# A change to a kernel

A Trainium2 kernel in raw Bass. Each change is traced through the code before it is run; then its result is given, and at the end why.

## The inputs

From the reference program:

~~~python
kernel_name = 'mk_cond_resid_d4_seqx_r2_3b558b'
~~~

The reference program's inputs, by name, type and shape:

~~~text
x: float32 [32, 128, 512]
itok_B_0_2: int32 [32]
itok_B_0_6: int32 [32]
condB_zX: float32 [32]
condB_zY: float32 [32]
condB_zR: float32 [32]
itok_B_0_7: int32 [32]
L0_cond_W1: float32 [512, 128]
L0_cond_b1: float32 [128]
L0_cond_v: float32 [128]
L1_cond_down_w: float32 [8, 512, 128]
L1_cond_down_b: float32 [8, 128]
L1_cond_up_w: float32 [8, 128, 512]
L1_cond_up_b: float32 [8, 512]
L1_cond_ln_g: float32 [8, 512]
L1_cond_ln_b: float32 [8, 512]
L3_cond_W1: float32 [512, 2048]
L3_cond_b1: float32 [2048]
L3_cond_W2: float32 [2048, 384]
L3_cond_b2: float32 [384]
L3_cond_We: float32 [8, 2048, 128]
L3_cond_be: float32 [8, 128]
~~~

## The kernel

This version passes the check below. Parts that the changes do not touch are left out, as marked.

~~~python
from contextlib import ExitStack
import concourse.bass as bass
from concourse import mybir
F32 = mybir.dt.float32
F32R = mybir.dt.float32r
I32 = mybir.dt.int32
BF16 = mybir.dt.bfloat16
ALU = mybir.AluOpType
ACT = mybir.ActivationFunctionType
AX = mybir.AxisListType
P = 128
NSEQ = 32
D = 512
DC = D // P
NPAIR = NSEQ // 2
TOK = 2 * P
HID = 2048
HC = HID // P
SH = 384
EX = 128
NPROF = 8
NEXP = 8
NEG = -1e30
# ... lines 24 to 38 stand in the diff
        def psum(name, shape):
            return ctx.enter_context(nc.psum_tensor(name, shape, F32))
        def sem(name):
            return ctx.enter_context(nc.semaphore(name))
        w1_hi = sb("w1_hi", [P, HC, DC, P], F32R)
# ... lines 44 to 65 stand in the diff
        ub_sb = sb("ub_sb", [P, D])
        lng_sb = sb("lng_sb", [P, D])
        lnb_sb = sb("lnb_sb", [P, D])
# ... lines 69 to 91 stand in the diff
        cnt = sb("cnt", [P, NSEQ])
        rows = sb("rows", [P, 2])
        half = sb("half", [P, 1])
# ... lines 95 to 97 left out
        rden = sb("rden", [P, 2])
# ... lines 99 to 104 stand in the diff
        sc = psum("sc", [P, 2, TOK])
        small = psum("small", [P, 4, P])
        turn = psum("turn", [P, DC, P])
        wide = psum("wide", [P, D])
# ... lines 109 to 115 stand in the diff
        w_in = [sem("w_in0"), sem("w_in1")]
        e_in = [sem(f"e_in{i}") for i in range(ESLOTS)]
        w1_hi_made, w1_lo_made = sem("w1_hi_made"), sem("w1_lo_made")
        w2_hi_made, w2_lo_made = sem("w2_hi_made"), sem("w2_lo_made")
        e_hi_made, e_lo_made = sem("e_hi_made"), sem("e_lo_made")
        xT_in, x_in = sem("xT_in"), sem("x_in")
        dw_in, uw_in = sem("dw_in"), sem("uw_in")
        ub_in, lnb_in, lng_in = sem("ub_in"), sem("lnb_in"), sem("lng_in")
        be_in = sem("be_in")
# ... lines 125 to 138 stand in the diff
        h_done, gelu_made = sem("h_done"), sem("gelu_made")
# ... lines 140 to 146 stand in the diff
            def index(row, k):
                return nc.sync.value_load(idx[0:1, row, bass.ds(k, 1)], min_val=0, max_val=7)
            def load_xT(s):
# ... lines 150 to 164 stand in the diff
            def load_biases(e, k):
                need(sp, xb_made, 2 * k)
                sp.dma_start(ub_sb[:, :], every(ub, e)).then_inc(ub_in, 16)
                sp.dma_start(lnb_sb[:, :], every(lnb, e)).then_inc(lnb_in, 16)
            def load_gain(e, k):
                need(sp, scaled_made, k)
                sp.dma_start(lng_sb[:, :], every(lng, e)).then_inc(lng_in, 16)
            def load_expert_bias(es, p):
                need(sp, res_made, 4 * p)
                for j in range(2):
                    sp.dma_start(be_sb[:, j, :], every(be, es[j])).then_inc(be_in, 16)
            def load_weights(w, es):
# ... lines 177 to 183 stand in the diff
                sp.dma_start(st[:, W1C + EX:W1C + EX + SH], w2[rows_, :]).then_inc(w_in[w % 2], 16)
                for j in range(2):
                    at = W1C + j * (EX + SH)
                    sp.dma_start(st[:, at:at + EX],
                                 we[bass.ds(es[j], 1), rows_, :].rearrange("a p n -> p (a n)")).then_inc(w_in[w % 2], 16)
            def load_experts(p, c, es):
                slot = c % ESLOTS
                if isinstance(p, int) and p == 1 and c < ESLOTS:
                    sp.wait_ge(w1_lo_made, HC)
                    sp.wait_ge(w2_lo_made, HC)
                else:
                    sp.wait_ge(e_lo_made, EPER * (p - 1) + c - ESLOTS + 1)
                for j in range(2):
                    sp.dma_start(estage[:, slot, :, j, :],
                                 we[bass.ds(es[j], 1), 2 * c * P:2 * (c + 1) * P, :].rearrange(
                                     "a (h p) n -> p (a h) n", p=P)).then_inc(e_in[slot], 16)
            def store(p):
                for j in range(2):
                    sp.wait_ge(sum_made, 4 * p + 2 * j + 2)
                    sp.dma_start(out[bass.ds(2 * p + j, 1)].rearrange("a p n -> p (a n)"), res[:, j, :]).then_inc(stored, 16)
            def step(p, front, mlp):
                s = p + 1
                more = front and not (isinstance(s, int) and s == NPAIR - 1)
                if mlp:
                    es = [index(1, 2 * p + j) for j in range(2)]
                if mlp and front:
                    es_next = [index(1, 2 * s + j) for j in range(2)]
                if front:
# ... lines 212 to 275 stand in the diff
            with nc.sync.Fori(1, NPAIR - 2) as p:
# ... lines 277 to 280 left out
            sp.wait_ge(stored, 16 * NSEQ)
        @block.gpsimd
        def _(pool):
            def fill(tile, value):
                pool.memset(tile, value).then_inc(masks_made, 1)
# ... lines 286 to 292 stand in the diff
                pool.affine_select(out=tile, in_=tile, compare_op=op, fill=value, base=base,
                                   pattern=[[step_f, n]], channel_multiplier=step_p).then_inc(masks_made, 1)
# ... lines 295 to 341 stand in the diff
                step(p, True, True)
            step(NPAIR - 1, False, True)
        @block.scalar
# ... lines 345 to 355 stand in the diff
                s = p + 1
                first = isinstance(p, int) and p == 0
                for t in range(HC):
                    if mlp:
                        n = HC * p + t
                        act.wait_ge(h_done, n + 1)
                        act.activation(h_slot(t), h_slot(t), ACT.Gelu, bias=b1_sb[:, t:t + 1]).then_inc(gelu_made, 1)
# ... lines 363 to 369 stand in the diff
                        for j in range(2):
                            act.activation(prob[:, j, :], prob[:, j, :], ACT.Exp, bias=nmax[:, j:j + 1],
# ... lines 372 to 395 stand in the diff
                        c = t // 2 + 1
                        if c < EPER and not first:
                            split_experts_hi(p, c)
                        if c == EPER and front:
                            split_experts_hi(p + 1, 0)
# ... lines 401 to 408 stand in the diff
                step(p, True, True)
            step(NPAIR - 1, False, True)
        @block.vector
        def _(dve):
            made = [0]
            def table(ins):
                made[0] += 1
# ... lines 416 to 430 stand in the diff
                table(dve.tensor_scalar(nzr[:, :], cnt[:, :], 0.0, None, ALU.is_equal))
                table(dve.tensor_scalar(qb[:, :], cnt[:, :], 1.0, None, ALU.is_equal))
                table(dve.tensor_tensor(cnt[:, :], nzr[:, :], qb[:, :], ALU.add))
# ... lines 434 to 450 stand in the diff
                                  experts_of(w2e_hi, c).bitcast(F32), ALU.subtract).then_inc(e_lo_made, 1)
            def add_residual(p):
                dve.wait_ge(out_done, HC * (p + 1))
                need(dve, res_made, 4 * (p + 1))
                for j, cols, at in ((0, slice(0, SH), EX), (0, slice(SH, D), 0), (1, slice(0, SH), 0), (1, slice(SH, D), SH)):
                    dve.tensor_tensor(res[:, j, cols], acc[j][:, at:at + cols.stop - cols.start], res[:, j, cols],
                                      ALU.add).then_inc(sum_made, 1)
            def step(p, front, mlp):
                s = p + 1
                first = isinstance(p, int) and p == 0
                for t in range(HC):
# ... lines 462 to 475 left out
                    if mlp:
# ... lines 477 to 482 left out
                        dve.tensor_tensor(h_lo[:, t % 2, :], h_slot(t), h_hi[:, t % 2, :].bitcast(F32),
                                          ALU.subtract).then_inc(h_lo_made, 1)
                    if front and t == 1:
                        need(dve, sc_done, s + 1)
                        need(dve, pen_made, 6 * (s + 1))
                        dve.tensor_tensor(prob[:, :, :], sc[:, 1, :].rearrange("p (j n) -> p j n", j=2), prob[:, :, :],
                                          ALU.add).then_inc(ms_made, 1)
                        need(dve, ms_made, s + 1)
# ... lines 491 to 496 stand in the diff
                        need(dve, den_made, s + 1)
# ... lines 498 to 545 stand in the diff
                        c = t // 2 + 1
                        if c < EPER and not first:
# ... lines 548 to 550 left out
                for j in range(2 if front else 0):
                    need(dve, x3T_hi_made, 2 * s + j + 1)
# ... lines 553 to 558 stand in the diff
                step(p, True, True)
# ... lines 560 to 562 left out
        def _(pe):
            def mlp_in(p, t):
                n = HC * p + t
                if isinstance(p, int) and p == 0:
                    pe.wait_ge(w1_lo_made, t + 1)
# ... lines 568 to 575 left out
            def mlp_out(p, t):
# ... lines 577 to 584 left out
                for j in range(2):
                    cols = slice(j * P, j * P + D)
# ... lines 587 to 590 left out
            def transposes(dst, src, done):
# ... lines 592 to 597 stand in the diff
                    need(pe, th_made, s)
                    for c in range(DC):
                        last = pe.matmul(sc[:, 0, :], l0_w1_sb[:, c, :], xT_v[:, c, :], start=(c == 0), stop=(c == DC - 1))
                    last.then_inc(hid_done, 1)
# ... lines 602 to 653 stand in the diff
                    if mlp and t == 0 and not (isinstance(p, int) and p == 0):
                        mlp_out(p - 1, HC - 1)
# ... lines 656 to 659 left out
                    if front and t == HC - 1:
                        for j in range(2):
                            need(pe, x3_made, 2 * s + j + 1)
                            if j == 0:
                                need(pe, x1T_made, 2 * s + 2)
# ... lines 665 to 673 stand in the diff
                step(p, True, True)
# ... lines 675 to 680 stand in the diff
    import numpy as np
    import concourse.bacc as bacc
    from concourse.bass_utils import run_bass_kernel_spmd as run
    def row(name):
        return np.ascontiguousarray(inputs[name]).reshape(1, -1)
    def same(name):
        return np.ascontiguousarray(inputs[name])
    x = same("x")
    arrays = {
# ... lines 690 to 702 stand in the diff
# ... lines 703 to 709 left out
~~~

## The check

Each version is built for the chip and then run in the instruction-level simulator with its race detector on. The run must end, and the outputs must be finite and agree with the reference within bounds. A version can fail by a data race, a semaphore race, a deadlock, NaN or inf, wrong values, a read of memory that it has not written, or a refusal by the build. The simulator fills memory that was never written with NaN and refuses most reads of bytes that still belong to an earlier tile. The race detector takes semaphore waits and drains, with what follows from them, as order. Queue order serves between TensorE's matmuls and transposes, except in the row-tile case below; on another engine it does not order a compute instruction's write after an earlier compute instruction's read, whatever the distance. It also counts as data races, when nothing orders them, two engines on one PSUM bank and 32-partition quadrant, reads included; two matmuls from different row tiles of one tiling mode into one bank and quadrant; and two Pool instructions in which different Q7 cores both read or both write the same 16 partitions, the cores being counted from each operand's start partition. A wait on an engine's compute instruction covers its earlier compute instructions. Most reads of SBUF or PSUM bytes last written under another tensor's name are refused, padding included.

## Change 1, to the kernel above

~~~diff
--- before.py
+++ after.py
@@ -24,15 +24,18 @@
 EPS = 1e-5
 W1C = DC * P
 W2C = EX + SH + EX
-ESLOTS = 4
+ESLOTS = 2
 EPER = HC // 2
-WEIGHTS_EARLY = 8
+WEIGHTS_EARLY = 13
+T_PT, T_POOL, T_TURN, T_DOWN, T_UP, T_LAP = (3, 5), (4, 6), (5, 7), (6, 8), (7, 9), (10, 12)
+T_NORM, T_X2 = (8, 10), (9, 11)
+T_RES = 3
 def need(eng, sem, n):
     if isinstance(n, int) and n <= 0:
         return
     eng.wait_ge(sem, n)
-def build(nc, x, xT, pt, prof, zX, zY, zR, expert, l0_w1, l0_b1, l0_v, dw, db, uw, ub, lng, lnb,
-          w1, b1T, w2, b2, we, be, out):
+def build(nc, x, xT, pt, prof, zXYR, expert, l0_w1, cols_in, dw, db, uw, ub, lng, lnb,
+          w1, w2, b2, we, be, out):
     with ExitStack() as ctx:
         def sb(name, shape, dt=F32):
             return ctx.enter_context(nc.sbuf_tensor(name, shape, dt))
@@ -44,22 +47,25 @@
         w1_lo = sb("w1_lo", [P, HC, DC, P], F32R)
         w2e_hi = sb("w2e_hi", [P, HC, W2C], F32R)
         w2e_lo = sb("w2e_lo", [P, HC, W2C], F32R)
-        stage = sb("stage", [P, 2, W1C + W2C])
-        estage = stage[:, :, :].rearrange("p a n -> p (a n)")[:, 0:ESLOTS * 2 * 2 * EX].rearrange(
-            "p (s h j n) -> p s h j n", s=ESLOTS, h=2, j=2)
+        stage = sb("stage", [P, W1C + W2C])
+        res_stage = sb("res_stage", [P, W1C + W2C])
+        wstage = [stage[:, :], res_stage[:, :]]
+        estage = stage[:, 0:ESLOTS * 2 * 2 * EX].rearrange("p (s h j n) -> p s h j n", s=ESLOTS, h=2, j=2)
+        res = res_stage[:, 0:2 * D].rearrange("p (j n) -> p j n", j=2)
         x3T_hi = sb("x3T_hi", [P, DC, TOK], F32R)
         x3T_lo = sb("x3T_lo", [P, DC, TOK], F32R)
         h_hi = sb("h_hi", [P, 2, TOK], F32R)
         h_lo = sb("h_lo", [P, 2, TOK], F32R)
         x3 = sb("x3", [P, 2, D])
-        res = sb("res", [P, 2, D])
         fm = sb("fm", [P, DC * TOK])
         xT_v = fm[:, :].rearrange("p (c n) -> p c n", c=DC)
         x1T_v = fm[:, :].rearrange("p (j c n) -> p j c n", j=2, c=DC)
         xt = sb("xt", [P, 2, D])
-        ya = sb("ya", [P, D])
-        xb = sb("xb", [P, D])
-        x2 = sb("x2", [P, D + 2])
+        ya = sb("ya", [P, 2, D])
+        wide_hi = sb("wide_hi", [P, D], F32R)
+        wide_lo = sb("wide_lo", [P, D], F32R)
+        side_hi = sb("side_hi", [P, P], F32R)
+        side_lo = sb("side_lo", [P, P], F32R)
         dw_sb = sb("dw_sb", [P, DC, P])
         uw_sb = sb("uw_sb", [P, D])
         db_sb = sb("db_sb", [P, 1])
@@ -69,23 +75,19 @@
         be_sb = sb("be_sb", [P, 2, EX])
         b2_sb = sb("b2_sb", [P, SH])
         th = sb("th", [P, TOK])
-        z = th[:, 0:P]
-        probT = th[:, P:2 * P]
         prob = sb("prob", [P, 2, P])
         l0_w1_sb = sb("l0_w1_sb", [P, DC, P])
         vrep = sb("vrep", [P, P])
         ident = sb("ident", [P, P])
         after = sb("after", [P, P], BF16)
         before = sb("before", [P, P], BF16)
-        lap = sb("lap", [P, P])
-        l0_b1_sb = sb("l0_b1_sb", [P, 1])
-        l0_v_sb = sb("l0_v_sb", [P, 1])
-        b1_sb = sb("b1_sb", [P, HC])
+        lap = sb("lap", [P, P], F32R)
+        cols = sb("cols", [P, HC + 2])
+        b1_sb, l0_b1_sb, l0_v_sb = cols[:, 0:HC], cols[:, HC:HC + 1], cols[:, HC + 1:HC + 2]
         idx = sb("idx", [1, 2, NSEQ], I32)
         pt_i = sb("pt_i", [P, NSEQ], I32)
-        zx = sb("zx", [P, NSEQ])
-        zy = sb("zy", [P, NSEQ])
-        zr = sb("zr", [P, NSEQ])
+        zxyr = sb("zxyr", [P, 3, NSEQ])
+        zx, zy, zr = (zxyr[:, i, :] for i in range(3))
         nzr = sb("nzr", [P, NSEQ])
         qb = sb("qb", [P, NSEQ])
         cp = sb("cp", [P, 3, NSEQ])
@@ -99,6 +101,7 @@
         stats = sb("stats", [P, 6])
         mv = sb("mv", [P, 2])
         vpe = sb("vpe", [P, 1])
+        warm = sb("warm", [P, 1])
         rstd = sb("rstd", [P, 1])
         acc = [psum("acc0", [P, D]), psum("acc1", [P, D])]
         h_ps = [psum("h_ps0", [P, D]), psum("h_ps1", [P, D])]
@@ -109,7 +112,7 @@
         turned = [turn[:, :, :], wide[:, :].rearrange("p (c n) -> p c n", c=DC)]
         def h_slot(t):
             return h_ps[t % 2][:, 0:TOK]
-        consts_in = sem("consts_in")
+        l0_in, par_in, b2_in = sem("l0_in"), sem("par_in"), sem("b2_in")
         idx_in = sem("idx_in")
         masks_made = sem("masks_made")
         tab = sem("tab")
@@ -125,14 +128,16 @@
         hid_done, th_made, sc_done = sem("hid_done"), sem("th_made"), sem("sc_done")
         pen_made, ms_made, nmax_made = sem("pen_made"), sem("ms_made"), sem("nmax_made")
         exp_made, den_made, rden_made = sem("exp_made"), sem("den_made"), sem("rden_made")
-        pT_done, pT_made, pool_done, x1_made = sem("pT_done"), sem("pT_made"), sem("pool_done"), sem("x1_made")
+        pT_done, pool_done, x1_made = sem("pT_done"), sem("pool_done"), sem("x1_made")
+        wide_hi_made, wide_lo_made = sem("wide_hi_made"), sem("wide_lo_made")
+        side_hi_made, side_lo_made = sem("side_hi_made"), sem("side_lo_made")
         xb_made = sem("xb_made")
         x1T_done, x1T_made = sem("x1T_done"), sem("x1T_made")
         down_done, z_made, up_done = sem("down_done"), sem("z_made"), sem("up_done")
         y_made, stats_made, mv_made = sem("y_made"), sem("stats_made"), sem("mv_made")
         eps_set, vpe_made, rstd_made = sem("eps_set"), sem("vpe_made"), sem("rstd_made")
         norm_made, scaled_made = sem("norm_made"), sem("scaled_made")
-        x2_made, pad_made = sem("x2_made"), sem("pad_made")
+        x2_made, edge_made = sem("x2_made"), sem("edge_made")
         nb_made, q_made, u_made = sem("nb_made"), sem("q_made"), sem("u_made")
         v_made, lap_done, x3_made = sem("v_made"), sem("lap_done"), sem("x3_made")
         x3T_done, x3T_hi_made, x3T_lo_made = sem("x3T_done"), sem("x3T_hi_made"), sem("x3T_lo_made")
@@ -140,7 +145,6 @@
         h_hi_made, h_lo_made = sem("h_hi_made"), sem("h_lo_made")
         out_done = sem("out_done")
         res_made, sum_made, stored = sem("res_made"), sem("sum_made"), sem("stored")
-        NCONST = 10
         block = ctx.enter_context(nc.Block())
         @block.sync
         def _(sp):
@@ -150,15 +154,16 @@
                 need(sp, down_done, 2 * s)
                 sp.dma_start(xT_v, xT[:, bass.ds(s * TOK, TOK)].rearrange("(c p) n -> p c n", p=P)).then_inc(xT_in, 16)
             def load_x(s):
-                need(sp, xb_made, 4 * s)
-                need(sp, x1T_done, 2 * s)
+                need(sp, wide_lo_made, 6 * s)
+                need(sp, u_made, 2 * s)
+                need(sp, nb_made, 2 * s)
                 sp.dma_start(xt[:, :, :], x[bass.ds(2 * s, 2)].rearrange("j p n -> p j n")).then_inc(x_in, 16)
             def load_down(e, k):
                 need(sp, z_made, k)
                 sp.dma_start(dw_sb[:, :, :], dw[bass.ds(e, 1)].rearrange("a (c p) n -> p (a c) n", p=P)).then_inc(dw_in, 16)
                 sp.dma_start(db_sb[:, :], db[bass.ds(e, 1)].rearrange("a (p o) -> p (a o)", o=1)).then_inc(dw_in, 16)
-            def load_up(e, k):
-                need(sp, up_done, k)
+            def load_up(e, split_before):
+                need(sp, wide_lo_made, split_before)
                 sp.dma_start(uw_sb[:, :], uw[bass.ds(e, 1)].rearrange("a p n -> p (a n)")).then_inc(uw_in, 16)
             def every(src, e):
                 return src[bass.ds(e, 1)].rearrange("a n -> (a n)").partition_broadcast(P)
@@ -177,7 +182,7 @@
                 if w >= 2:
                     sp.wait_ge(w1_lo_made, w - 1)
                     sp.wait_ge(w2_lo_made, w - 1)
-                st = stage[:, w % 2, :]
+                st = wstage[w % 2]
                 rows_ = slice(w * P, (w + 1) * P)
                 sp.dma_start(st[:, 0:W1C].rearrange("p (c n) -> p c n", c=DC),
                              w1[:, rows_].rearrange("(c p) n -> p c n", p=P)).then_inc(w_in[w % 2], 16)
@@ -212,64 +217,58 @@
                     e1 = index(0, 2 * s + 1)
                 if more:
                     e2 = index(0, 2 * s + 2)
+                first = isinstance(p, int) and p == 0
                 for t in range(HC):
-                    if mlp and t == 1 and not (isinstance(p, int) and p == 0):
+                    if mlp and t == 1 and not first:
                         store(p - 1)
                     if mlp and t % 2 == 0:
-                        c = t // 2 + 5
-                        first = isinstance(p, int) and p == 0
-                        if first and t == 8:
+                        c = t // 2 + 1 + ESLOTS
+                        if first and t == 6:
                             for cc in range(ESLOTS):
                                 load_experts(1, cc, es_next)
-                        if (not first and (c < EPER or front)) or (first and t == 14):
+                        if (not first and (c < EPER or front)) or (first and t == HC - 2):
                             load_experts(p + c // EPER, c % EPER, es if c < EPER else es_next)
+                    if mlp and front and t == 4:
+                        load_expert_bias(es_next, s)
                     if front and t == 5:
                         load_biases(e1, 2 * s + 1)
-                    if mlp and front and t == 6:
-                        load_expert_bias(es_next, s)
-                    if front and t == 7:
+                    if front and t == 6:
                         load_down(e1, 2 * s + 1)
+                        load_up(e1, 6 * s + 3)
                     if front and t == 8:
-                        load_up(e1, 2 * s + 1)
-                    if front and t == 9:
                         load_gain(e1, 2 * s + 1)
-                    if more and t == 11:
+                    if more and t == 9:
                         load_xT(s + 1)
                         load_down(e2, 2 * s + 2)
-                    if more and t == 12:
+                        load_up(e2, 6 * s + 4)
+                        load_biases(e2, 2 * s + 2)
+                    if more and t == 11:
+                        load_gain(e2, 2 * s + 2)
+                    if more and t == 13:
                         load_x(s + 1)
-                        load_up(e2, 2 * s + 2)
-                        load_biases(e2, 2 * s + 2)
-                    if more and t == 13:
-                        load_gain(e2, 2 * s + 2)
-                    if front and not mlp and t % 2 == 1 and t // 2 + 2 < WEIGHTS_EARLY:
-                        load_weights(t // 2 + 2, es_first)
-                    if front and not mlp and t == HC - 1:
-                        for w in range(WEIGHTS_EARLY, WEIGHTS_EARLY + 2):
-                            load_weights(w, es_first)
-                    if mlp and isinstance(p, int) and p == 0 and t + WEIGHTS_EARLY + 2 < HC:
-                        load_weights(t + WEIGHTS_EARLY + 2, es)
+                    if front and not mlp and 2 <= t < WEIGHTS_EARLY + 2:
+                        load_weights(t, es_first)
+                    if first and t == 0:
+                        load_weights(HC - 1, es)
+            load_xT(0)
+            sp.dma_start(l0_w1_sb[:, :, :], l0_w1.rearrange("(c p) n -> p c n", p=P)).then_inc(l0_in, 16)
+            sp.dma_start(cols[:, :], cols_in).then_inc(l0_in, 16)
+            sp.dma_start(pt_i[:, :], pt.rearrange("a n -> (a n)").partition_broadcast(P)).then_inc(par_in, 16)
             sp.dma_start(idx[:, 0, :], prof).then_inc(idx_in, 16)
             sp.dma_start(idx[:, 1, :], expert).then_inc(idx_in, 16)
-            load_xT(0)
-            sp.dma_start(l0_w1_sb[:, :, :], l0_w1.rearrange("(c p) n -> p c n", p=P)).then_inc(consts_in, 16)
-            sp.dma_start(l0_b1_sb[:, :], l0_b1).then_inc(consts_in, 16)
-            sp.dma_start(l0_v_sb[:, :], l0_v).then_inc(consts_in, 16)
-            sp.dma_start(pt_i[:, :], pt.rearrange("a n -> (a n)").partition_broadcast(P)).then_inc(consts_in, 16)
-            for dst, src in ((zx, zX), (zy, zY), (zr, zR)):
-                sp.dma_start(dst[:, :], src.rearrange("a n -> (a n)").partition_broadcast(P)).then_inc(consts_in, 16)
             load_x(0)
-            sp.dma_start(b1_sb[:, :], b1T).then_inc(consts_in, 16)
-            sp.dma_start(b2_sb[:, :], b2.rearrange("a n -> (a n)").partition_broadcast(P)).then_inc(consts_in, 16)
+            sp.dma_start(zxyr[:, :, :].rearrange("p a n -> p (a n)"),
+                         zXYR.rearrange("a n -> (a n)").partition_broadcast(P)).then_inc(par_in, 16)
             sp.wait_ge(idx_in, 32)
             e_first = index(0, 0)
             es_first = [index(1, j) for j in range(2)]
+            load_biases(e_first, 0)
             load_down(e_first, 0)
             load_up(e_first, 0)
-            load_biases(e_first, 0)
+            load_weights(0, es_first)
             load_gain(e_first, 0)
-            for w in range(2):
-                load_weights(w, es_first)
+            load_weights(1, es_first)
+            sp.dma_start(b2_sb[:, :], b2.rearrange("a n -> (a n)").partition_broadcast(P)).then_inc(b2_in, 16)
             load_expert_bias(es_first, 0)
             step(-1, True, False)
             step(0, True, True)
@@ -286,7 +285,8 @@
             fill(ident[:, :], 0.0)
             fill(after[:, :], 0.0)
             fill(before[:, :], 0.0)
-            fill(lap[:, :], 0.0)
+            lap_raw = ya[:, 0, 0:P]
+            fill(lap_raw, 0.0)
             fill(half[:, :], -0.5)
             pool.wait_ge(masks_made, 5)
             def mark(tile, value, base, step_p, step_f, op, n=P):
@@ -295,47 +295,47 @@
             mark(ident[:, :], 1.0, 0, 1, -1, ALU.not_equal)
             mark(after[:, :], 1.0, 0, 1, -1, ALU.is_ge)
             mark(before[:, :], 1.0, 0, -1, 1, ALU.is_ge)
-            mark(lap[:, :], -2.0, 0, 1, -1, ALU.not_equal)
+            mark(lap_raw, -2.0, 0, 1, -1, ALU.not_equal)
             pool.wait_ge(masks_made, 9)
-            mark(lap[:, :], 1.0, -1, 1, -1, ALU.not_equal)
+            mark(lap_raw, 1.0, -1, 1, -1, ALU.not_equal)
             pool.wait_ge(masks_made, 10)
-            mark(lap[:, :], 1.0, 1, 1, -1, ALU.not_equal)
+            mark(lap_raw, 1.0, 1, 1, -1, ALU.not_equal)
             pool.wait_ge(masks_made, 11)
-            mark(lap[:, 0:1], 2.0, -1, 1, 0, ALU.not_equal, 1)
-            mark(lap[:, P - 1:P], 2.0, -(P - 2), 1, 0, ALU.not_equal, 1)
+            mark(lap_raw[:, 0:1], 2.0, -1, 1, 0, ALU.not_equal, 1)
+            mark(lap_raw[:, P - 1:P], 2.0, -(P - 2), 1, 0, ALU.not_equal, 1)
+            pool.wait_ge(masks_made, 13)
+            pool.tensor_copy(lap[:, :], lap_raw).then_inc(masks_made, 1)
             def step(p, front, mlp):
                 s = p + 1
                 for t in range(HC):
-                    for j in range(2 if front else 0):
-                        k = 2 * s + j
-                        if t == (4, 10)[j]:
-                            need(pool, x1_made, k + 1)
-                            need(pool, v_made, k)
-                            need(pool, ub_in, 16 * (k + 1))
-                            pool.tensor_tensor(ya[:, :], xt[:, j, :], ub_sb[:, :], ALU.add).then_inc(xb_made, 1)
-                            need(pool, lnb_in, 16 * (k + 1))
-                            pool.tensor_tensor(xb[:, :], xt[:, j, :], lnb_sb[:, :], ALU.add).then_inc(xb_made, 1)
-                        if t == (7, 11)[j]:
-                            need(pool, vpe_made, k + 1)
-                            pool.tensor_tensor(rstd[:, :], vpe[:, :], half[:, :], ALU.pow).then_inc(rstd_made, 1)
-                        if t == (8, 12)[j]:
-                            need(pool, norm_made, k + 1)
-                            need(pool, lng_in, 16 * (k + 1))
-                            pool.tensor_tensor(ya[:, :], ya[:, :], lng_sb[:, :], ALU.mult).then_inc(scaled_made, 1)
-                        if t == (9, 13)[j]:
-                            need(pool, pad_made, k + 1)
-                            pool.tensor_tensor(ya[:, :], x2[:, 0:D], x2[:, 2:D + 2], ALU.add).then_inc(nb_made, 1)
-                            need(pool, q_made, k + 1)
-                            pool.tensor_tensor(xb[:, :], xb[:, :], x2[:, 1:D + 1], ALU.mult).then_inc(u_made, 1)
-                    if mlp and t == 5:
+                    if mlp and t == T_RES:
                         need(pool, stored, 32 * p)
                         need(pool, x3_made, 2 * (p + 1))
                         need(pool, be_in, 32 * (p + 1))
                         if isinstance(p, int) and p == 0:
-                            pool.wait_ge(consts_in, 16 * NCONST - 16)
+                            pool.wait_ge(b2_in, 16)
+                            pool.wait_ge(w1_lo_made, HC)
+                            pool.wait_ge(w2_lo_made, HC)
                         for j in range(2):
                             pool.tensor_tensor(res[:, j, 0:SH], x3[:, j, 0:SH], b2_sb[:, :], ALU.add).then_inc(res_made, 1)
                             pool.tensor_tensor(res[:, j, SH:D], x3[:, j, SH:D], be_sb[:, j, :], ALU.add).then_inc(res_made, 1)
+                    for j in range(2 if front else 0):
+                        k = 2 * s + j
+                        if t == T_POOL[j]:
+                            need(pool, x1_made, k + 1)
+                            need(pool, v_made, k - 1)
+                            need(pool, ub_in, 16 * (k + 1))
+                            pool.tensor_tensor(ya[:, j, :], xt[:, j, :], ub_sb[:, :], ALU.add).then_inc(xb_made, 1)
+                            need(pool, lnb_in, 16 * (k + 1))
+                            need(pool, x3T_done, 2 * s)
+                            need(pool, res_made, 4 * s)
+                            pool.tensor_tensor(x3[:, j, :], xt[:, j, :], lnb_sb[:, :], ALU.add).then_inc(xb_made, 1)
+                        if t == T_UP[j]:
+                            need(pool, vpe_made, k + 1)
+                            pool.tensor_tensor(rstd[:, :], vpe[:, :], half[:, :], ALU.pow).then_inc(rstd_made, 1)
+                        if t == T_X2[j]:
+                            need(pool, x2_made, k + 1)
+                            pool.tensor_tensor(ya[:, j, 1:D - 1], xt[:, j, 0:D - 2], xt[:, j, 2:D], ALU.add).then_inc(nb_made, 1)
             step(-1, True, False)
             step(0, True, True)
             with nc.gpsimd.Fori(1, NPAIR - 1) as p:
@@ -345,11 +345,11 @@
         def _(act):
             def split_weights_hi(w):
                 act.wait_ge(w_in[w % 2], 64 * (w // 2 + 1))
-                st = stage[:, w % 2, :]
+                st = wstage[w % 2]
                 act.copy(w1_hi[:, w, :, :], st[:, 0:W1C].rearrange("p (c n) -> p c n", c=DC)).then_inc(w1_hi_made, 1)
                 act.copy(w2e_hi[:, w, :], st[:, W1C:W1C + W2C]).then_inc(w2_hi_made, 1)
             def split_experts_hi(p, c):
-                act.wait_ge(e_in[c % ESLOTS], 64 * (p - 1) + 32 * (c // ESLOTS) + 32)
+                act.wait_ge(e_in[c % ESLOTS], 32 * (EPER // ESLOTS) * (p - 1) + 32 * (c // ESLOTS) + 32)
                 act.wait_ge(out_done, HC * (p - 1) + 2 * c + 2)
                 act.copy(experts_of(w2e_hi, c), estage[:, c % ESLOTS, :, :, :]).then_inc(e_hi_made, 1)
             def step(p, front, mlp):
@@ -363,7 +363,6 @@
                     if front and t == 0:
                         need(act, hid_done, s + 1)
                         need(act, sc_done, s)
-                        need(act, up_done, 2 * s)
                         act.activation(th[:, :], sc[:, 0, :], ACT.Tanh, bias=l0_b1_sb[:, 0:1]).then_inc(th_made, 1)
                     if front and t == 1:
                         need(act, nmax_made, s + 1)
@@ -372,24 +371,45 @@
                                            accum_out=esum[:, j:j + 1]).then_inc(exp_made, 1)
                     for j in range(2 if front else 0):
                         k = 2 * s + j
-                        if t == (3, 7)[j]:
+                        if t == T_PT[j]:
+                            need(act, x_in, 16 * (s + 1))
+                            if j == 0:
+                                need(act, lap_done, k)
+                            else:
+                                need(act, pool_done, k)
+                            act.copy(wide_hi[:, :], xt[:, j, :]).then_inc(wide_hi_made, 1)
+                            if j == 0:
+                                need(act, up_done, k)
                             need(act, pT_done, k + 1)
-                            need(act, pool_done, k)
-                            act.copy(probT, small[:, 0, :]).then_inc(pT_made, 1)
-                        if t == (5, 9)[j]:
+                            act.copy(side_hi[:, :], small[:, 0, :]).then_inc(side_hi_made, 1)
+                        if t == T_TURN[j]:
                             need(act, x1T_done, k + 1)
                             act.copy(x1T_v[:, j, :, :], turn[:, :, :]).then_inc(x1T_made, 1)
-                        if t == (6, 10)[j]:
+                        if t == T_DOWN[j]:
+                            need(act, uw_in, 16 * (k + 1))
+                            if j == 0:
+                                need(act, pool_done, k + 2)
+                            else:
+                                need(act, up_done, k)
+                            act.copy(wide_hi[:, :], uw_sb[:, :]).then_inc(wide_hi_made, 1)
                             need(act, down_done, k + 1)
                             need(act, dw_in, 32 * (k + 1))
-                            need(act, up_done, k)
-                            act.activation(z, small[:, 1, :], ACT.Relu, bias=db_sb[:, 0:1]).then_inc(z_made, 1)
-                        if t == (9, 13)[j]:
+                            act.activation(small[:, 1, :], small[:, 1, :], ACT.Relu, bias=db_sb[:, 0:1]).then_inc(z_made, 1)
+                            need(act, z_made, k + 1)
+                            act.copy(side_hi[:, :], small[:, 1, :]).then_inc(side_hi_made, 1)
+                        if t == T_X2[j]:
                             need(act, x2_made, k + 1)
-                            act.activation(xb[:, :], x2[:, 1:D + 1], ACT.Identity, bias=qb[:, bass.ds(k, 1)],
+                            if j == 0:
+                                need(act, up_done, k + 2)
+                            else:
+                                need(act, lap_done, k)
+                            act.copy(wide_hi[:, :], xt[:, j, :]).then_inc(wide_hi_made, 1)
+                            if isinstance(k, int) and k == 0:
+                                act.wait_ge(tab, TAB_OPS)
+                            act.activation(x3[:, j, :], xt[:, j, :], ACT.Identity, bias=qb[:, bass.ds(k, 1)],
                                            scale=nzr[:, bass.ds(k, 1)]).then_inc(q_made, 1)
-                    if front and not mlp and t % 2 == 1:
-                        split_weights_hi(t // 2)
+                    if front and not mlp and 2 <= t < WEIGHTS_EARLY + 2:
+                        split_weights_hi(t - 2)
                     if first and t + WEIGHTS_EARLY < HC:
                         split_weights_hi(t + WEIGHTS_EARLY)
                     if mlp and t % 2 == 0:
@@ -401,8 +421,9 @@
                 for j in range(2 if front else 0):
                     need(act, x3T_done, 2 * s + j + 1)
                     act.copy(x3T_hi[:, :, j * P:(j + 1) * P], turned[j]).then_inc(x3T_hi_made, 1)
-            act.wait_ge(consts_in, 16 * NCONST - 16)
-            act.wait_ge(tab, TAB_OPS)
+            act.wait_ge(masks_made, 5)
+            act.activation(warm[:, :], half[:, :], ACT.Tanh)
+            act.wait_ge(l0_in, 32)
             step(-1, True, False)
             step(0, True, True)
             with nc.scalar.Fori(1, NPAIR - 1) as p:
@@ -416,15 +437,16 @@
                 ins.then_inc(tab, 1)
                 dve.wait_ge(tab, made[0])
             def setup():
-                dve.wait_ge(consts_in, 16 * NCONST - 16)
+                dve.wait_ge(l0_in, 32)
                 table(dve.memset(vrep[:, :], 1.0))
                 table(dve.tensor_scalar(vrep[:, :], vrep[:, :], l0_v_sb[:, 0:1], None, ALU.mult))
+                dve.wait_ge(par_in, 32)
                 table(dve.tensor_copy(cnt[:, :], pt_i[:, :]))
                 table(dve.tensor_scalar(cp[:, 0, :], cnt[:, :], 0.0, NEG, ALU.is_equal, ALU.mult))
                 table(dve.tensor_scalar(cp[:, 1, :], cnt[:, :], 1.0, NEG, ALU.is_equal, ALU.mult))
                 table(dve.tensor_tensor(cp[:, 2, :], cp[:, 0, :], cp[:, 1, :], ALU.add))
                 table(dve.tensor_scalar(cp[:, 2, :], cp[:, 2, :], -1.0, NEG, ALU.mult, ALU.add))
-                dve.wait_ge(masks_made, 13)
+            def setup_counts():
                 table(dve.tensor_reduce(rows[:, 0:1], after[:, :], AX.X, ALU.add))
                 table(dve.tensor_reduce(rows[:, 1:2], before[:, :], AX.X, ALU.add))
                 table(dve.tensor_scalar(rows[:, :], rows[:, :], -1.0, float(P), ALU.mult, ALU.add))
@@ -434,17 +456,23 @@
                 table(dve.tensor_scalar(cnt[:, :], cnt[:, :], -float(P - 1), float(P - 1), ALU.mult, ALU.add))
                 table(dve.scalar_tensor_tensor(cnt[:, :], nzr[:, :], rows[:, 0:1], cnt[:, :], ALU.mult, ALU.add))
                 table(dve.scalar_tensor_tensor(cnt[:, :], qb[:, :], rows[:, 1:2], cnt[:, :], ALU.mult, ALU.add))
-                table(dve.tensor_scalar(nzr[:, :], zr[:, :], -1.0, None, ALU.mult))
-                table(dve.tensor_scalar(qb[:, :], zr[:, :], 1.0, None, ALU.add))
-                table(dve.scalar_tensor_tensor(qb[:, :], zx[:, :], -2.0, qb[:, :], ALU.mult, ALU.add))
+                table(dve.tensor_scalar(nzr[:, :], zr, -1.0, None, ALU.mult))
+                table(dve.tensor_scalar(qb[:, :], zr, 1.0, None, ALU.add))
+                table(dve.scalar_tensor_tensor(qb[:, :], zx, -2.0, qb[:, :], ALU.mult, ALU.add))
             def split_weights_lo(w):
-                st = stage[:, w % 2, :]
+                st = wstage[w % 2]
                 dve.wait_ge(w1_hi_made, w + 1)
                 dve.tensor_tensor(w1_lo[:, w, :, :], st[:, 0:W1C].rearrange("p (c n) -> p c n", c=DC),
                                   w1_hi[:, w, :, :].bitcast(F32), ALU.subtract).then_inc(w1_lo_made, 1)
                 dve.wait_ge(w2_hi_made, w + 1)
                 dve.tensor_tensor(w2e_lo[:, w, :], st[:, W1C:W1C + W2C], w2e_hi[:, w, :].bitcast(F32),
                                   ALU.subtract).then_inc(w2_lo_made, 1)
+            def split_wide_lo(source, w):
+                need(dve, wide_hi_made, w + 1)
+                dve.tensor_tensor(wide_lo[:, :], source, wide_hi[:, :].bitcast(F32), ALU.subtract).then_inc(wide_lo_made, 1)
+            def split_side_lo(source, v):
+                need(dve, side_hi_made, v + 1)
+                dve.tensor_tensor(side_lo[:, :], source, side_hi[:, :].bitcast(F32), ALU.subtract).then_inc(side_lo_made, 1)
             def split_experts_lo(p, c):
                 dve.wait_ge(e_hi_made, EPER * (p - 1) + c + 1)
                 dve.tensor_tensor(experts_of(w2e_lo, c), estage[:, c % ESLOTS, :, :, :],
@@ -491,6 +519,8 @@
                         need(dve, exp_made, 2 * s)
                         dve.tensor_reduce(nmax[:, :], prob[:, :, :], AX.X, ALU.max, negate=True).then_inc(nmax_made, 1)
                     if front and t == 2:
+                        if not mlp:
+                            setup_counts()
                         need(dve, exp_made, 2 * s + 2)
                         need(dve, x1_made, 2 * s)
                         dve.tensor_tensor(den[:, :], esum[:, :], cnt[:, bass.ds(2 * s, 2)], ALU.mult).then_inc(den_made, 1)
@@ -498,48 +528,60 @@
                         dve.reciprocal(rden[:, :], den[:, :]).then_inc(rden_made, 1)
                     for j in range(2 if front else 0):
                         k = 2 * s + j
-                        if t == (4, 8)[j]:
+                        if t == T_PT[j]:
+                            split_wide_lo(xt[:, j, :], 6 * s + j)
+                            split_side_lo(small[:, 0, :], 4 * s + j)
+                        if t == T_POOL[j]:
                             need(dve, pool_done, k + 1)
                             need(dve, rden_made, s + 1)
-                            need(dve, x_in, 16 * (s + 1))
+                            need(dve, wide_lo_made, 6 * s + j + 1)
                             dve.scalar_tensor_tensor(xt[:, j, :], wide[:, :], rden[:, j:j + 1], xt[:, j, :],
                                                      ALU.mult, ALU.add).then_inc(x1_made, 1)
-                        if t == (7, 11)[j]:
+                        if t == T_DOWN[j]:
+                            split_wide_lo(uw_sb[:, :], 6 * s + 2 + j)
+                            split_side_lo(small[:, 1, :], 4 * s + 2 + j)
+                        if t == T_UP[j]:
                             need(dve, up_done, k + 1)
                             need(dve, xb_made, 2 * k + 1)
-                            dve.tensor_tensor(ya[:, :], wide[:, :], ya[:, :], ALU.add).then_inc(y_made, 1)
+                            dve.tensor_tensor(ya[:, j, :], wide[:, :], ya[:, j, :], ALU.add).then_inc(y_made, 1)
                             need(dve, y_made, k + 1)
-                            dve.bn_stats(stats[:, :], ya[:, :]).then_inc(stats_made, 1)
+                            dve.bn_stats(stats[:, :], ya[:, j, :]).then_inc(stats_made, 1)
                             need(dve, stats_made, k + 1)
                             dve.memset(vpe[:, :], EPS).then_inc(eps_set, 1)
                             dve.bn_aggr(mv[:, :], stats[:, :]).then_inc(mv_made, 1)
                             need(dve, eps_set, k + 1)
                             need(dve, mv_made, k + 1)
                             dve.tensor_tensor(vpe[:, :], mv[:, 1:2], vpe[:, :], ALU.add).then_inc(vpe_made, 1)
-                        if t == (8, 12)[j]:
+                        if t == T_NORM[j]:
                             need(dve, rstd_made, k + 1)
-                            dve.tensor_scalar(ya[:, :], ya[:, :], mv[:, 0:1], rstd[:, 0:1], ALU.subtract,
+                            dve.tensor_scalar(ya[:, j, :], ya[:, j, :], mv[:, 0:1], rstd[:, 0:1], ALU.subtract,
                                               ALU.mult).then_inc(norm_made, 1)
-                        if t == (9, 13)[j]:
+                            need(dve, norm_made, k + 1)
+                            need(dve, lng_in, 16 * (k + 1))
+                            dve.tensor_tensor(ya[:, j, :], ya[:, j, :], lng_sb[:, :], ALU.mult).then_inc(scaled_made, 1)
+                        if t == T_X2[j]:
                             need(dve, scaled_made, k + 1)
                             need(dve, xb_made, 2 * k + 2)
-                            need(dve, lap_done, k)
-                            need(dve, u_made, k)
-                            dve.tensor_tensor(x2[:, 1:D + 1], ya[:, :], xb[:, :], ALU.add).then_inc(x2_made, 1)
+                            need(dve, x1T_done, k + 1)
+                            dve.tensor_tensor(xt[:, j, :], ya[:, j, :], x3[:, j, :], ALU.add).then_inc(x2_made, 1)
                             need(dve, x2_made, k + 1)
-                            dve.tensor_copy(x2[:, 0:D + 2:D + 1], x2[:, 2:D:D - 3]).then_inc(pad_made, 1)
-                        if t == (10, 14)[j]:
+                            dve.tensor_scalar(ya[:, j, 0:D:D - 1], xt[:, j, 1:D - 1:D - 3], 2.0, None,
+                                              ALU.mult).then_inc(edge_made, 1)
+                            split_wide_lo(xt[:, j, :], 6 * s + 4 + j)
+                            need(dve, q_made, k + 1)
+                            dve.tensor_tensor(x3[:, j, :], x3[:, j, :], xt[:, j, :], ALU.mult).then_inc(u_made, 1)
+                        if t == T_LAP[j]:
                             need(dve, u_made, k + 1)
-                            need(dve, res_made, 4 * s)
-                            need(dve, x3T_done, 2 * s)
-                            dve.scalar_tensor_tensor(x3[:, j, :], ya[:, :], zx[:, bass.ds(k, 1)], xb[:, :],
+                            need(dve, edge_made, k + 1)
+                            need(dve, nb_made, k + 1)
+                            dve.scalar_tensor_tensor(x3[:, j, :], ya[:, j, :], zx[:, bass.ds(k, 1)], x3[:, j, :],
                                                      ALU.mult, ALU.add).then_inc(v_made, 1)
                             need(dve, v_made, k + 1)
                             need(dve, lap_done, k + 1)
                             dve.scalar_tensor_tensor(x3[:, j, :], wide[:, :], zy[:, bass.ds(k, 1)], x3[:, j, :],
                                                      ALU.mult, ALU.add).then_inc(x3_made, 1)
-                    if front and not mlp and t % 2 == 1:
-                        split_weights_lo(t // 2)
+                    if front and not mlp and 2 <= t < WEIGHTS_EARLY + 2:
+                        split_weights_lo(t - 2)
                     if first and t + WEIGHTS_EARLY < HC:
                         split_weights_lo(t + WEIGHTS_EARLY)
                     if mlp and t % 2 == 0:
@@ -553,6 +595,7 @@
                     dve.tensor_tensor(x3T_lo[:, :, j * P:(j + 1) * P], turned[j],
                                       x3T_hi[:, :, j * P:(j + 1) * P].bitcast(F32), ALU.subtract).then_inc(x3T_lo_made, 1)
             setup()
+            dve.wait_ge(masks_made, MASK_OPS)
             step(-1, True, False)
             step(0, True, True)
             with nc.vector.Fori(1, NPAIR - 1) as p:
@@ -592,6 +635,10 @@
                 for c in range(DC):
                     last = pe.transpose(dst[:, c, :], src[:, c * P:(c + 1) * P], ident[:, :])
                 last.then_inc(done, 1)
+            def split_product(dst, done):
+                pe.matmul(dst, side_hi[:, :], wide_hi[:, :], start=True, stop=False)
+                pe.matmul(dst, side_hi[:, :], wide_lo[:, :], start=False, stop=False)
+                pe.matmul(dst, side_lo[:, :], wide_hi[:, :], start=False, stop=True).then_inc(done, 1)
             def front_piece(s, t):
                 if t == 0:
                     need(pe, xT_in, 16 * (s + 1))
@@ -602,52 +649,54 @@
                 if t == 1:
                     need(pe, th_made, s + 1)
                     need(pe, ms_made, s)
+                    if isinstance(s, int) and s == 0:
+                        pe.wait_ge(tab, 2)
                     pe.matmul(sc[:, 1, :], vrep[:, :], th[:, :], start=True, stop=True).then_inc(sc_done, 1)
                 for j in range(2):
                     k = 2 * s + j
-                    if t == (3, 7)[j]:
+                    if t == T_PT[j]:
                         need(pe, exp_made, k + 1)
-                        need(pe, z_made, k)
+                        need(pe, side_lo_made, 4 * s + j)
                         pe.transpose(small[:, 0, :], prob[:, j, :], ident[:, :]).then_inc(pT_done, 1)
-                    if t == (4, 8)[j]:
-                        need(pe, pT_made, k + 1)
-                        need(pe, x_in, 16 * (s + 1))
+                    if t == T_POOL[j]:
+                        need(pe, side_lo_made, 4 * s + j + 1)
+                        need(pe, wide_lo_made, 6 * s + j + 1)
                         if j == 0:
                             need(pe, x3T_lo_made, 2 * s)
                         else:
-                            need(pe, y_made, k)
-                        pe.matmul(wide[:, :], probT, xt[:, j, :], start=True, stop=True).then_inc(pool_done, 1)
-                    if t == (5, 9)[j]:
+                            need(pe, x1_made, k)
+                        split_product(wide[:, :], pool_done)
+                    if t == T_TURN[j]:
                         need(pe, x1_made, k + 1)
                         if j == 0:
                             need(pe, x3T_lo_made, 2 * s)
                         else:
                             need(pe, x1T_made, k)
                         transposes(turn, xt[:, j, :], x1T_done)
-                    if t == (6, 10)[j]:
+                    if t == T_DOWN[j]:
                         need(pe, x1T_made, k + 1)
                         need(pe, dw_in, 32 * (k + 1))
-                        need(pe, pT_made, (2 * s + 1, 2 * s + 2)[j])
-                        need(pe, z_made, k)
+                        need(pe, side_lo_made, 4 * s + j + 2)
                         for c in range(DC):
                             last = pe.matmul(small[:, 1, :], dw_sb[:, c, :], x1T_v[:, j, c, :], start=(c == 0),
                                              stop=(c == DC - 1))
                         last.then_inc(down_done, 1)
-                    if t == (7, 11)[j]:
-                        need(pe, z_made, k + 1)
-                        need(pe, uw_in, 16 * (k + 1))
-                        if j == 0:
-                            need(pe, x1_made, k + 1)
-                        else:
-                            need(pe, x3_made, k)
-                        pe.matmul(wide[:, :], z, uw_sb[:, :], start=True, stop=True).then_inc(up_done, 1)
-                    if t == (10, 14)[j]:
-                        need(pe, x2_made, k + 1)
+                    if t == T_UP[j]:
+                        need(pe, side_lo_made, 4 * s + j + 3)
+                        need(pe, wide_lo_made, 6 * s + j + 3)
                         if j == 0:
                             need(pe, x1_made, k + 2)
                         else:
-                            need(pe, y_made, k + 1)
-                        pe.matmul(wide[:, :], lap[:, :], x2[:, 1:D + 1], start=True, stop=True).then_inc(lap_done, 1)
+                            need(pe, y_made, k)
+                        split_product(wide[:, :], up_done)
+                    if t == T_LAP[j]:
+                        need(pe, wide_lo_made, 6 * s + j + 5)
+                        if j == 0:
+                            need(pe, y_made, k + 2)
+                        else:
+                            need(pe, x3_made, k)
+                        pe.matmul(wide[:, :], lap[:, :], wide_hi[:, :], start=True, stop=False)
+                        pe.matmul(wide[:, :], lap[:, :], wide_lo[:, :], start=False, stop=True).then_inc(lap_done, 1)
             def step(p, front, mlp):
                 s = p + 1
                 for t in range(HC):
@@ -665,9 +714,8 @@
                             transposes(turned[j], x3[:, j, :], x3T_done)
                     if mlp and t > 0:
                         mlp_out(p, t - 1)
-            pe.wait_ge(consts_in, 16 * NCONST - 16)
-            pe.wait_ge(masks_made, 13)
-            pe.wait_ge(tab, TAB_OPS)
+            pe.wait_ge(masks_made, MASK_OPS)
+            pe.wait_ge(l0_in, 32)
             step(-1, True, False)
             step(0, True, True)
             with nc.tensor.Fori(1, NPAIR - 1) as p:
@@ -675,6 +723,7 @@
             step(NPAIR - 1, False, True)
             mlp_out(NPAIR - 1, HC - 1)
 TAB_OPS = 19
+MASK_OPS = 14
 def experts_of(w2e, c):
     return w2e[:, 2 * c:2 * c + 2, :].rearrange("p h (b n) -> p h b n", n=EX)[:, :, 0:5:4, :]
 def kernel(**inputs):
@@ -690,13 +739,15 @@
         "x": x,
         "xT": np.ascontiguousarray(x.reshape(NSEQ * P, D).T),
         "pt": row("itok_B_0_2"), "prof": row("itok_B_0_6"),
-        "zX": row("condB_zX"), "zY": row("condB_zY"), "zR": row("condB_zR"),
+        "zXYR": np.concatenate([row("condB_zX"), row("condB_zY"), row("condB_zR")], axis=1),
         "expert": row("itok_B_0_7"),
-        "l0_w1": same("L0_cond_W1"), "l0_b1": same("L0_cond_b1").reshape(P, 1), "l0_v": same("L0_cond_v").reshape(P, 1),
+        "l0_w1": same("L0_cond_W1"),
+        "cols": np.ascontiguousarray(np.concatenate([same("L3_cond_b1").reshape(HC, P), row("L0_cond_b1"),
+                                                     row("L0_cond_v")]).T),
         "dw": same("L1_cond_down_w"), "db": same("L1_cond_down_b"),
         "uw": same("L1_cond_up_w"), "ub": same("L1_cond_up_b"),
         "lng": same("L1_cond_ln_g"), "lnb": same("L1_cond_ln_b"),
-        "w1": same("L3_cond_W1"), "b1T": np.ascontiguousarray(same("L3_cond_b1").reshape(HC, P).T),
+        "w1": same("L3_cond_W1"),
         "w2": same("L3_cond_W2"), "b2": row("L3_cond_b2"),
         "we": same("L3_cond_We"), "be": same("L3_cond_be"),
     }
~~~

### Trace

**1. The hunks, in order.**
- Constants: ESLOTS 4→2, WEIGHTS_EARLY 8→13, tick tuples T_*, T_RES=3; `zXYR` and `cols_in` replace six arguments.
- SBUF: `stage` is split into `stage`/`res_stage`, with `res` a view of the latter; `ya` gets two slots; `wide_hi/lo` and `side_hi/lo` (F32R) are added; `xb`, `x2`, `z`, `probT` go; `lap` becomes F32R; `cols`, `zxyr`, `warm` are new.
- Semaphores: `l0_in`, `par_in`, `b2_in`, wide/side hi/lo and `edge_made` replace `consts_in`, `pT_made`, `pad_made`.
- SP: loads are retimed and their waits changed.
- Pool: lap is built in `ya`; res moves to tick 3; the lnb sum goes to `x3`; neighbours go into `ya`.
- ACT: hi copies, Relu in PSUM, q into `x3`.
- DVE: lo splits, gain, edges, u, later counts.
- PE: three-matmul products, two-matmul lap. Host: concatenated arrays.

**2. Weights.** Step −1 loads w=2..14 at t=2..14, and `split_weights_hi(t - 2)` splits 0..12. Load 14 waits `w1_lo_made` ≥ 13, met by DVE's split 12 at t=14. Step 0 splits 13, 14, 15 at t=0, 1, 2; `load_weights(HC - 1, es)` waits for 14, met at t=0. No cycle appears. Each load increments by 64, matching `64 * (w // 2 + 1)`.

**3. Experts, two slots.** Each slot receives four loads per pair, 128 counts, and `32 * (EPER // ESLOTS)` is 128. Step 0 loads chunks 0,1 at t=6 and chunk 2 at t=14 (`c = 7 + 1 + 2 = 10`, so c%8=2), waiting `e_lo_made` ≥ 1, supplied by split (1,0) at t=14. For p=1, t=0 loads chunk 3 after 2, supplied by that tick's c=1 split. A middle trip at t=10 loads the next pair's chunk 0, waiting 8p−1, chunk 6 split at t=10. The last pair stops at c=7. The view uses 1024 of `stage`'s 1152 columns.

**4. Does `res` overwrite an unsplit odd weight?** Pool at p=0 waits `w1_lo_made` and `w2_lo_made` ≥ HC. Weight 15 is split at DVE t=2, and nothing up to there needs Pool's tick-3 result in the printed code. SP's expert-bias load at t=4 waits `res_made` 4s, produced at Pool t=3. Pool's `stored` ≥ 32p comes from SP t=1, which needs `add_residual(p-1)`. Its call stands in omitted lines, and its out_done wait is met by PE t=0.

**5. `wide_hi`/`wide_lo`.** The split order by tick is 3, 5, 6, 8, 9, 11, giving indices 6s..6s+5, as written. ACT's rewrites wait, in order, for `lap_done` 2s, `pool_done` 2s+1, `pool_done` 2s+2, `up_done` 2s+1, `up_done` 2s+2, `lap_done` 2s+1. Each names the preceding PE reader, and PE waited for the lo split, so DVE's read is covered too. DVE's lo rewrite follows through `wide_hi_made`. At t=6 ACT needs pool 1: PE does down 0, then pool 1, with inputs from ticks 4 and 5. At t=9 ACT needs up 1 and x2; up 1 needs only `y_made` 2s+1 from t=7. No loop.

**6. `side_*` and bank `small`.** The order is 3, 5, 6, 8. Transposes wait `side_lo_made` 4s+j, down waits 4s+j+2; thus PE never enters while ACT or DVE reads the bank. ACT writes Relu to `small[:, 1, :]`, waits its own `z_made`, copies; DVE waits `side_hi_made`. An fp32 ScalarE write to PSUM is allowed by the Trainium skill's PSUM page. Side operands are reused after `up_done` 2s, `pool_done` 2s+1, `pool_done` 2s+2 and `up_done` 2s+1.

**7. Bank `wide`.** Writers wait for x3T_lo 2s, x1 2s+1, x1 2s+2, y 2s+1, y 2s+2, x3 2s+1, and the final transpose for x3 2s+2. Every earlier reader is closed.

**8. `xt` and `x3`.** x1 overwrites xt after its lo split and pool. x2 overwrites after `xb_made` 2k+2 and `x1T_done`. `load_x` waits six splits, both u and both nb; edge precedes the split, and q precedes u. Pool writes `x3` after `x3T_done` 2s and `res_made` 4s; ACT's q after x2_made; DVE's u after q_made; v after u. Ordered at k=0, 2 and 30 alike.

**9. `ya`.** Slot j is rewritten after `v_made` k−1, the completion of sequence k−2. Was Pool's lap copy still reading `ya`? Pool first waits `x1_made`, and DVE's steps started only after `MASK_OPS` = 14, the copy. Mask counts run 5, 6–9, 10, 11, 12–13, 14, with waits between. Edges: `0:D:D - 1` is {0, 511}, from {1, 510} doubled; Pool fills 1..510. These interleave without sharing bytes, and v waits both. The old padded sum gave the same values. A detector using bounding ranges would object; the code touches disjoint bytes.

**10. Statistics and loads.** DVE waits `rstd_made` before reusing vpe; Pool's next pow follows through `vpe_made`. uw reload thresholds 6s+3 and 6s+4 name splits 2 and 3. Gain, bias and down loads wait for their readers, each issued one or more ticks before need; lng for j=1 is issued at t=8 and read at t=10.

**11. Tables.** Setup makes 7 entries, `setup_counts` 12: 19 = TAB_OPS. PE needs 2 for vrep; ACT waits 19 before q at k=0, while DVE finished counts at t=2. `warm` reads `half` after the five fills.

**12. Operands, space, host.** hi/lo are written as F32R by copy or subtract; DVE takes one PSUM input. lap holds −2, 1, 2, and the dropped lo×lo term is tiny. SBUF falls: −4096 res, +2048 ya, −4104 xb/x2, +5120 splits. `cols` is [128, 18] as `[HC+2, P].T`. The array key is `cols` and the argument `cols_in`; array order matches the parameters, but the call is left out, as is whether a DRAM name may equal an SBUF name.

**13. Weighing.** No ordering, count or value fault follows from printed lines. The riskiest new access is ACT rewriting `wide_hi` six times per pair, closed by the `pool_done`/`up_done`/`lap_done` waits. Residual doubt lies in the omitted host call and the interleaved `ya` writes. The forecast is a pass.

Verdict before the run: it passes the check (chance of passing: 80 in 100).

### Result

The version passed the check.

## Why change 1 passed

A near version failed with a data race:

~~~text
RaceCondition: Single-core race (core 0)
READ(stage) without proper synchronization with prior op WRITE(stage) that updates e_in0 to 144, but this READ only waited on e_in0 >= 128. The prior op is SDMA packets on HWDGE queue of SP (qSPDynamicHW) engines 0,1,2,3,4,5,6,7,8,9,10,11,12,13,14,15 (#143 on engine 0).
Prior Instruction I-839 :  SP DMACopy out=[dt.float32@stage_set:[[1152, 128], [256, 2], [1, 128]], R64[SP_bcreg0_lo:SP_bcreg0_hi]] in=[dt.float32@in_we_set:R[SP_tmp_837][[128, 128], [16384, 2], [1, 128]], R64[SP_bcreg0_lo:SP_bcreg0_hi]] queue=qSPDynamicHW mode=Copy oob_is_err=True cce_op=AluOpType.bypass single_packet=False ant_dge_precooked=True  update:S[e_in0]+=16
[cut]
~~~

From that version to this one:

~~~diff
--- before.py
+++ after.py
@@ -350,5 +350,5 @@
                 act.copy(w2e_hi[:, w, :], st[:, W1C:W1C + W2C]).then_inc(w2_hi_made, 1)
             def split_experts_hi(p, c):
-                act.wait_ge(e_in[c % ESLOTS], 64 * (p - 1) + 32 * (c // ESLOTS) + 32)
+                act.wait_ge(e_in[c % ESLOTS], 32 * (EPER // ESLOTS) * (p - 1) + 32 * (c // ESLOTS) + 32)
                 act.wait_ge(out_done, HC * (p - 1) + 2 * c + 2)
                 act.copy(experts_of(w2e_hi, c), estage[:, c % ESLOTS, :, :, :]).then_inc(e_hi_made, 1)
~~~

The easiest place to break was the expert staging count after `ESLOTS` went from 4 to 2. `load_experts` adds 16 for each of two experts, 32 per chunk. Eight chunks over two slots give each slot four chunks per pair, so `e_in0` rises by 128 per pair.

The passing wait `32 * (EPER // ESLOTS) * (p - 1) + 32 * (c // ESLOTS) + 32` steps by 128. For pair 2, chunk 0 it asks for 160, which is both DMAs of that load: 144, then 160.

The near version kept `64 * (p - 1)`, right only for two chunks per slot. Pair 1 still works, since its `p - 1` is 0 and the factor drops out: chunk 6 waits 128, as it should. Pair 2, chunk 0 then waits only 96, a value already met. The message fits: the write reaches `e_in0` 144, while the read had waited only for 128. The reader is not named; it is likely ACT's copy in `split_experts_hi(p + 1, 0)` at t = 14 of step 1, with the 128 left from chunk 6.

The deciding rule is that a DMA's data has landed only at its full count of 16 (the Trainium skill's DMA page). The message applies it. Reuse of a slot is held by the `e_lo_made` wait in `load_experts`.

On a chip. No chip run of this version is shown, and a pass in the simulator leaves that open.

The trace in hindsight. The forecast was right. Step 3 decided it: "128 counts, and `32 * (EPER // ESLOTS)` is 128" is the line that the near version lacked.

One statement is false. Step 5: "up 1 needs only `y_made` 2s+1 from t=7". That matmul also waits `side_lo_made` 4s+4 and `wide_lo_made` 6s+4, both supplied at tick 8, so the absence of a loop still holds.

The pass settles, for the simulator, step 9's doubt over interleaved `ya` bytes and step 12's over the host call and names. Steps 3 and 4 relied on left-out lines for the DVE expert split and the `add_residual` call.

To carry over. When a change alters the number of staging slots, recompute how much each slot's semaphore rises per outer trip and check every wait's per-trip factor on the second trip, since the first trip can be right with the old factor.
